# A change to a kernel

A Trainium2 kernel in raw Bass. Each change is traced through the code before it is run; then its result is given, and at the end why.

## The inputs

From the reference program:

~~~python
kernel_name = 'mk_cond_resid_d4_seqx_r4_e90b1c'
~~~

The reference program's inputs, by name, type and shape:

~~~text
x: float32 [128, 64, 1024]
itok_B_8_3872: int32 [128]
itok_B_0_15: int32 [128]
itok_B_6_15: int32 [128]
itok_B_0_2: int32 [128]
L0_cond_log_dt: float32 [64]
L0_cond_C: float32 [64, 64, 2]
L0_cond_log_A_real: float32 [64, 64]
L0_cond_A_imag: float32 [64, 64]
L0_cond_D: float32 [64]
L1_cond_weights: float32 [16, 64, 64]
L2_cond_base_weight: float32 [1024, 1024]
L2_cond_base_bias: float32 [1024]
L2_cond_lora_A_w: float32 [32, 16, 1024]
L2_cond_lora_B_w: float32 [32, 1024, 16]
L3_cond_W: float32 [1024, 1024]
L3_cond_lora_A: float32 [5, 1024, 32]
L3_cond_lora_B_w: float32 [1024, 32]
~~~

## The kernel

This version passes the check below. Parts that the changes do not touch are left out, as marked.

~~~python
import math
import concourse.bass as bass
from concourse import mybir
F32, F32R = mybir.dt.float32, mybir.dt.float32r
I32, U8 = mybir.dt.int32, mybir.dt.uint8
ALU = mybir.AluOpType
ACT = mybir.ActivationFunctionType
B, C, T = 128, 64, 1024
N = 64
P = 128
K8 = T // P
S1 = 16
A2N, R2 = 32, 16
L3N, R3 = 5, 32
AR, LR = A2N * R2, L3N * R3
G = 32
HB = T // 2
TILES = B // 2
KR = 2 * R2 + 2 * R3
KS = 2 * R2 + R3
KC = 2 * R2 + 2
ROUND = 1.5 * 2.0 ** 23
TWO_PI = 6.283184
LOG2E = 1.4426950408889634
LN2_HI, LN2_LO = 0.693145751953125, 1.4286068203094172e-06
QT = T // 4
TOEP = 3 * QT
TFOLD = 3 * QT - P
RAW0 = TOEP + TFOLD - T
LAYOUT_END = 229368
K4 = half_t = K8 // 2
WIDE = HB + KR
HALF = HB // 2
BLOCK = 2 * (4 * WIDE + 3 * HB)
M1, M2, M5, M4 = range(4)
M6, M7, M3 = range(3)
H_AT = (HB, 0, HB, 0)
D_AT = (0, KR, 0, KR)
def program(nc, x, steps, cond, adapter, labeler, log_dt, ssm_c, log_a_real, a_imag, ssm_d,
            mix_w, w2, bias2, lora2_a, lora2_b, w3, lora3_a, lora3_b, out):
    base = (nc.sbuf_base + 63) // 64 * 64
    def at(name, shape, dtype, offset):
        size = math.prod(shape[1:]) * mybir.dt.size(dtype)
        assert base + offset + size <= LAYOUT_END, (name, base + offset + size)
        return nc.alloc_sbuf_tensor_at(name, shape, dtype, offset=base + offset), (offset + size + 31) // 32 * 32
    def f(ap):
        return ap.bitcast(F32)
    weights, o_fixed = at("weights", [P, 4, BLOCK], F32R, 0)
    o_w = [4 * BLOCK * i for i in range(4)]
    def wide(i, half, m):
        start = (half * 4 + m) * WIDE
        return weights[:, i, start:start + WIDE]
    def plain(i, half, m):
        start = 8 * WIDE + (half * 3 + m) * HB
        return weights[:, i, start:start + HB]
    def quadrant(i, half, m):
        return wide(i, half, m)[:, D_AT[m]:D_AT[m] + HB]
# ... lines 58 to 85 left out
    def nat(name, cols, dtype=F32, parts=C):
        nonlocal o
        t, o = at(name, [parts, cols], dtype, o)
        return t
# ... lines 90 to 136 left out
    for name, to, shape, dtype in (("toep_raw0", toep_raw, [P, TOEP + TFOLD], F32), ("xt0", xt, [P, T], F32)):
# ... lines 138 to 142 left out
        for name, to, shape, dtype in (
                ("ut", ut, [P, 2, K8, P], F32R), ("dt", dt, [P, 2, 2, P], F32R), ("utf", utf, [P, 3, P], F32),
                ("toep", toep, [P, 2, TOEP + TFOLD], F32R), ("tri", tri, [P, P], F32)):
# ... lines 146 to 161 left out
    def place(name, shape, dtype=F32):
        nonlocal o
        t, o = at(name, shape, dtype, o)
        return t
# ... lines 166 to 170 left out
    def both(name, shape, dtype=F32):
        return [place(f"{name}{v}", shape, dtype) for v in range(2)]
# ... lines 173 to 179 left out
    psum = nc.alloc_psum_tensor("ps", [P, 4 * T], F32)
    ps = [psum[:, i * T:(i + 1) * T] for i in range(4)]
    kern_d = nc.dram_tensor("kern_d", [C, T + P], F32).ap()
    x1_d = nc.dram_tensor("x1_d", [B, C, T], F32).ap()
    b2_d = nc.dram_tensor("b2_d", [A2N, R2, 2, T], F32).ap()
    c_d = nc.dram_tensor("c_d", [AR + 1, LR], F32).ap()
    b3_d = nc.dram_tensor("b3_d", [R3, 2, T], F32).ap()
    row_d = nc.dram_tensor("row_d", [2, T], F32).ap()
    a2_d = nc.dram_tensor("a2_d", [A2N, P, K8 * R2], F32).ap()
    a3_d = nc.dram_tensor("a3_d", [L3N, P, K8 * R3], F32).ap()
    ORDER = [(f"t{i}", 1 + i % 3) for i in range(K8)] + [
# ... lines 191 to 193 left out
    J = {name: j for j, (name, _) in enumerate(ORDER)}
    JOBS = len(ORDER)
    BLOCKS = (0, 4, 1, 5, 2, 6, 3, 7)
    STAGED = [("d0", p2[0]), ("d4", p2[4])] + [(f"b2_{m}", b2raw[:, :, m * P:(m + 1) * P]) for m in range(3)] + [
        ("d1", p2[1]), ("d5", p2[5]), ("d2", p2[2]), ("d6", p2[6]), ("d3", p2_late[0]), ("d7", p2_late[1]), ("b2_3", b2raw3)]
    def target(name):
        return ps[ORDER[J[name]][1]]
    def done(name):
        return J[name] + 1
    def freed(name):
        return J[name] + 1 if J[name] < J["par"] else J[name]
    SMALL, LATER = 3, 8
    CONSTS = 7 + 12 + 1
# ... lines 207 to 233 left out
    def ready(eng, semaphore, value):
        if not isinstance(value, int) or value > 0:
            eng.wait_ge(semaphore, value)
# ... lines 237 to 247 left out
    GROUPS = C // 4
    toep_view = bass.AP(tensor=kern_d.tensor, offset=0, ap=[[T + P, C], [1, P], [1, T]])
    b2_rows = b2_d.rearrange("a r h t -> (a r) h t")
    with nc.Block() as block:
        @block.sync
        def _(sp):
            for to, of in ((logs[:, 0:N], log_a_real), (logs[:, N:N + 1], log_dt.unsqueeze(1)), (aim[:], a_imag)):
                sp.dma_start(to, of).then_inc(in_small, 16)
            def load_p2(to, i, landed):
                cols = slice(i * P, (i + 1) * P)
                sp.dma_start(to[:], w2.rearrange("(c p) t -> p c t", p=P)[:, :, cols]).then_inc(landed, 16)
# ... lines 259 to 297 left out
            def load_x(k, u):
                if not isinstance(k, int) or k > 0:
                    sp.wait_ge(x1_stored[u], 16 * k)
                sp.dma_start(xt[u][:], x[:, bass.ds(4 * k + u, 1), :].squeeze(1)).then_inc(x_in[u], 16)
            def load_toep(k, u):
                h = 4 * k + u
                ready(sp, toep_hi, h - 1)
                ready(sp, toep_lo, h - 1)
                ready(sp, dt_lo, h - 1)
                sp.dma_start(toep_raw[u % 2][:, RAW0:], toep_view[bass.ds(h, 1), :, :].squeeze(0)).then_inc(toep_in[u % 2], 16)
            def store_x1(k, u):
                sp.wait_ge(x1_ready, 4 * k + u + 1)
                sp.dma_start(x1_d[:, bass.ds(4 * k + u, 1), :].squeeze(1), xt[u][:]).then_inc(x1_stored[u], 16)
# ... lines 311 to 322 left out
            def channel(k, u, loads=True):
                if loads or u < 1:
                    load_toep(k + (u + 3) // 4, (u + 3) % 4)
                    load_x(k + (u + 3) // 4, (u + 3) % 4)
                store_x1(k, u)
# ... lines 328 to 340 left out
            sp.wait_ge(a3_stored, 16)
        @block.gpsimd
        def _(pool):
            made = [0]
            def const(ins):
                made[0] += 1
                ins.then_inc(consts, 1)
                pool.wait_ge(consts, made[0])
            const(nc.gpsimd.memset(ident[:], 0.0))
            const(nc.gpsimd.affine_select(ident[:], ident[:], pattern=[[-1, P]], base=0, channel_multiplier=1,
                                          compare_op=ALU.not_equal, fill=1.0))
            const(nc.gpsimd.iota(grid[:, 0, :], pattern=[[-G, G]], base=G * (G - 1), channel_multiplier=0,
                                 allow_small_or_imprecise_dtypes=True))
            const(nc.gpsimd.iota(grid[:, 1, :], pattern=[[-1, G]], base=G - 1, channel_multiplier=0,
                                 allow_small_or_imprecise_dtypes=True))
            const(nc.gpsimd.memset(last[:], 0.0))
            const(nc.gpsimd.affine_select(last[:], last[:], pattern=[[0, 1]], base=1 - G, channel_multiplier=1,
                                          compare_op=ALU.not_equal, fill=1.0))
            const(nc.gpsimd.memset(zero[:], 0.0))
            for half, turns3 in enumerate(((0.25, 0.5, 0.25), (0.5, 0.75, 0.0))):
                for j, turn in enumerate(turns3):
                    const(nc.gpsimd.memset(phase[64 * half:64 * half + 64, j:j + 1], turn))
                    const(nc.gpsimd.memset(phase[64 * half:64 * half + 64, 3 + j:4 + j], turn * TWO_PI))
            const(nc.gpsimd.iota(ramp[:], pattern=[[1, T]], base=0, channel_multiplier=0,
                                 allow_small_or_imprecise_dtypes=True))
            assert made[0] == CONSTS
            steps_done = [0]
            def link(ins):
                steps_done[0] += 1
                ins.then_inc(pchain, 1)
                pool.wait_ge(pchain, steps_done[0])
            tt = nc.gpsimd.tensor_tensor
            def stage_low(n):
                pool.wait_ge(staged_hi, n + 1)
                tt(staged[n % 2][:, 1], STAGED[n][1][:], f(staged[n % 2][:, 0]), ALU.subtract).then_inc(staged_lo, 1)
            def w3_identity(i):
                pool.wait_ge(in_w3[i], 16)
                block_of = w3_raw[:, i, i * P:(i + 1) * P]
                tt(block_of, block_of, ident[:], ALU.add).then_inc(w3_ready, 1)
            def p2_identity(to, i, landed):
                pool.wait_ge(landed, 16)
                tt(to[:, i, :], to[:, i, :], ident[:], ALU.add).then_inc(p2_ready, 1)
            for i in range(K8):
# ... lines 384 to 392 left out
            def across(j):
                return part[:, j, :].unsqueeze(2).to_broadcast([P, C, G])
            def steps_of(j):
                return grid[:, j, :].unsqueeze(1).to_broadcast([P, C, G])
            pool.wait_ge(part_ready, 1)
            pool.wait_ge(bias_ready, 1)
            pool.wait_ge(job_done, done("t7"))
            tt(fac_v[:], across(1), steps_of(0), ALU.mult).then_inc(fac_turns, 1)
            tt(fac_t[:], across(0), steps_of(0), ALU.mult).then_inc(fac_decay, 1)
            stage_low(2)
            pool.wait_ge(fac_exp, 1)
            pool.wait_ge(fac_sin, 1)
            link(tt(fac_u[:], fac_u[:], fac_t[:], ALU.mult))
            tt(fac_u[:], fac_u[:], across(2), ALU.mult).then_inc(fac_sum, 1)
            stage_low(3)
            pool.wait_ge(fac_arg, 2)
            tt(fac_v[:], across(1), steps_of(1), ALU.mult).then_inc(fac_turns, 1)
            pool.wait_ge(fac_mid, 1)
            tt(fac_t[:], across(0), steps_of(1), ALU.mult).then_inc(fac_decay, 1)
            for n in range(4, len(STAGED)):
# ... lines 413 to 416 left out
            def toep_low(k, u):
                h = 4 * k + u
                pool.wait_ge(toep_hi, h + 1)
                nc.gpsimd.tensor_tensor(toep[u % 2][:, 1, 0:T], toep_raw[u % 2][:, :RAW0 - 1:-1], f(toep[u % 2][:, 0, 0:T]),
                                        ALU.subtract).then_inc(toep_lo, 1)
            def fold(k, u):
                k, u = k + u // 4, u % 4
                pool.wait_ge(toep_in[u % 2], 32 * k + 16 * (u // 2) + 16)
                raw = toep_raw[u % 2]
                tt(raw[:, 0:RAW0], raw[:, RAW0:2 * RAW0], raw[:, RAW0 + QT:2 * RAW0 + QT], ALU.add).then_inc(fold_begun, 1)
                pool.wait_ge(fold_begun, 4 * k + u + 1)
                tt(raw[:, RAW0:TFOLD], raw[:, 2 * RAW0:RAW0 + TFOLD], raw[:, 2 * RAW0 + QT:RAW0 + TFOLD + QT], ALU.add).then_inc(folded, 1)
            def channel(k, u, ahead=True):
                toep_low(k, u)
                if ahead:
                    fold(k, u + 1)
            fold(0, 0)
            for u in range(4):
                channel(0, u)
            with pool.Fori(1, GROUPS - 1) as k:
                for u in range(4):
                    channel(k, u)
            for u in range(4):
                channel(GROUPS - 1, u, ahead=u < 3)
            pool.wait_ge(in_mix, 32)
            for half in range(2):
                rows = slice(C * half, C * half + C)
                link(tt(mix[rows], mix[rows], ident[rows, C * half:C * half + C].unsqueeze(1).to_broadcast([C, S1, C]), ALU.add))
        @block.scalar
        def _(act):
            copy = nc.scalar.activation
            def trig(to, scale, bias):
                nc.scalar.activation(to, to, ACT.Sin, scale=scale, bias=bias).then_inc(fac_sin, 1)
            for to, of in ((cri[:], ssm_c.rearrange("h n c -> h (n c)")), (lens_i[:], steps.unsqueeze(1)),
                           (dcol[:], ssm_d.unsqueeze(0).to_broadcast([G, C])),
                           (bias8[:], bias2.rearrange("(c p) -> c p", p=P)),
                           (index[:, 0:B], cond.unsqueeze(0)), (index[:, B:2 * B], adapter.unsqueeze(0)),
                           (index[:, 2 * B:3 * B], labeler.unsqueeze(0)),
                           (b3t[:], bias2.unsqueeze(0).to_broadcast([P, T]))):
                act.dma_start(to, of).then_inc(in_later, 16)
            def stage_high(n):
                name, of = STAGED[n]
                if name == "b2_3":
                    act.wait_ge(in_b2_3, 16 * K8)
                elif name[0] == "b":
                    act.wait_ge(in_b2, 16 * K8)
                else:
                    act.wait_ge(p2_ready, (1, 2, 0, 0, 0, 3, 4, 5, 6, 9, 10)[n])
                if n >= 2:
                    act.wait_ge(job_done, done(STAGED[n - 2][0]))
                copy(staged[n % 2][:, 0], of[:], ACT.Copy).then_inc(staged_hi, 1)
            def lower_high(i):
                act.wait_ge(job_done, done(f"d{i}"))
                copy(quadrant(i, 0, M1), target(f"d{i}")[:, 0:HB], ACT.Copy).then_inc(d_hi, 1)
            def upper_high(i):
                t = target(f"d{i + 4}")
                act.wait_ge(job_done, done(f"d{i + 4}"))
                copy(quadrant(i, 0, M2), t[:, 0:HB], ACT.Copy).then_inc(d_hi, 1)
                act.wait_ge(d_raw, 4 * i + 3)
                copy(plain(i, 0, M3), t[:, HB:T], ACT.Copy).then_inc(d_hi, 1)
                copy(quadrant(i, 0, M5), raw_m5[i][:], ACT.Copy).then_inc(d_hi, 1)
                copy(plain(i, 0, M6), raw_m6[i][:], ACT.Copy).then_inc(d_hi, 1)
                copy(plain(i, 0, M7), raw_m7[i][:], ACT.Copy).then_inc(d_hi, 1)
                act.wait_ge(d_raw, 4 * i + 4)
                copy(quadrant(i, 0, M4), raw_m4[i][:], ACT.Copy).then_inc(d_hi, 1)
            def b2_high(m, to):
                act.wait_ge(job_done, done(f"b2_{m}"))
                copy(to[:, 0], target(f"b2_{m}"), ACT.Copy).then_inc(b2_hi, 1)
# ... lines 485 to 561 left out
        def _(dve):
            count = [0]
            def link(ins):
                count[0] += 1
                ins.then_inc(chain, 1)
                dve.wait_ge(chain, count[0])
            tt, ts, stt = nc.vector.tensor_tensor, nc.vector.tensor_scalar, nc.vector.scalar_tensor_tensor
            def p3_low(i):
                dve.wait_ge(job_hi, i + 1)
                tt(p3[:, i, 1, :], target(f"t{i}"), f(p3[:, i, 0, :]), ALU.subtract).then_inc(job_free, 1)
            def exp_parts(z, k, r, q, two_k, ki):
                link(ts(k, z, LOG2E, ROUND, ALU.mult, ALU.add))
                link(ts(k, k, ROUND, -126.0, ALU.subtract, ALU.max))
                link(ts(k, k, 127.0, None, ALU.min))
                link(stt(r, k, -LN2_HI, z, ALU.mult, ALU.add))
                link(stt(r, k, -LN2_LO, r, ALU.mult, ALU.add))
                link(ts(q, r, 1.0 / 40320, None, ALU.mult))
                for n in (5040, 720, 120, 24, 6, 2, 1):
                    link(stt(q, q, 1.0 / n, r, ALU.add, ALU.mult))
                link(ts(ki, k, 127.0, None, ALU.add))
                link(ts(two_k.bitcast(I32), ki, 23, None, ALU.logical_shift_left))
# ... lines 583 to 626 left out
            def both(j):
                return p4[:, j, :, :]
            def twice(t):
                return t[:].unsqueeze(1).to_broadcast([C, 2, N])
# ... lines 631 to 643 left out
            def bias_products(first, end):
                for c in range(first, end):
                    link(nc.vector.tensor_tensor_reduce(out=waste[:], in0=w3_raw[:, c, :], in1=b3t[:], scale=1.0, scalar=0.0,
                                                        op0=ALU.mult, op1=ALU.add, accum_out=bias_p3[:, c:c + 1]))
# ... lines 648 to 654 left out
            nc.vector.memset(waste[:, 0:1], 0.0).then_inc(bias_ready, 1)
            def reduced(to, of, j):
                link(ts(to, of, phase[:, j:j + 1], ROUND, ALU.add, ALU.add))
                stt(to, to, ROUND, of, ALU.subtract, ALU.subtract).then_inc(fac_arg, 1)
            def lower_low(i):
                t = target(f"d{i}")
                dve.wait_ge(job_done, done(f"d{i}"))
                nc.vector.tensor_copy(raw_m7[i][:], t[:, HB:T]).then_inc(d_raw, 1)
                dve.wait_ge(d_hi, 7 * i + 1)
                tt(quadrant(i, 1, M1), t[:, 0:HB], f(quadrant(i, 0, M1)), ALU.subtract)
                dve.wait_ge(d_raw, 4 * i + 1)
                tt(raw_m5[i][:], raw_m7[i][:], t[:, 0:HB], ALU.subtract).then_inc(job_free, 1)
            def upper_low(i):
# ... lines 668 to 677 left out
                tt(plain(i, 1, M3), t[:, HB:T], f(plain(i, 0, M3)), ALU.subtract).then_inc(job_free, 1)
                for n, (low, raw, high) in enumerate(((quadrant(i, 1, M5), raw_m5[i][:], quadrant(i, 0, M5)),
                                                      (plain(i, 1, M6), raw_m6[i][:], plain(i, 0, M6)),
                                                      (plain(i, 1, M7), raw_m7[i][:], plain(i, 0, M7)),
                                                      (quadrant(i, 1, M4), raw_m4[i][:], quadrant(i, 0, M4)))):
                    dve.wait_ge(d_hi, 7 * i + 4 + n)
                    if n == 3:
                        dve.wait_ge(d_raw, 4 * i + 4)
                    tt(low, raw, f(high), ALU.subtract)
            def b2_low(m, to):
                dve.wait_ge(b2_hi, m + 1)
                tt(to[:, 1], target(f"b2_{m}"), f(to[:, 0]), ALU.subtract).then_inc(job_free, 1)
# ... lines 690 to 695 left out
            def across(j):
                return part[:, j, :].unsqueeze(2).to_broadcast([P, C, G])
# ... lines 698 to 761 left out
            def transposed_low(k, u):
                h = 4 * k + u
                dve.wait_ge(utf_ready, h + 1)
                tt(ut[u % 2][:, 1], ps[0].rearrange("p (i b) -> p i b", i=K8), f(ut[u % 2][:, 0]),
                   ALU.subtract).then_inc(ut_lo, 1)
                dve.wait_ge(toep_hi, h + 1)
                tt(toep[u % 2][:, 1, T:], toep_raw[u % 2][:, RAW0 - 1::-1], f(toep[u % 2][:, 0, T:]), ALU.subtract)
                ready(dve, dt_lo, h)
                tt(udiff[:], ps[0][:, 0:QT].rearrange("p (i b) -> p i b", i=2), utf[u % 2][:, 0:2], ALU.subtract).then_inc(diff_ready, 1)
                dve.wait_ge(dt_hi, h + 1)
                tt(dt[u % 2][:, 1], udiff[:], f(dt[u % 2][:, 0]), ALU.subtract).then_inc(dt_lo, 1)
# ... lines 773 to 786 left out
            def channel(k, u, ahead=True):
                if ahead:
                    transposed_low(k + (u + 1) // 4, (u + 1) % 4)
                masked(k, u)
# ... lines 791 to 800 left out
        def _(pe):
            mm = nc.tensor.matmul
            PASSES = ((0, 0), (0, 1), (1, 0))
            def job(name):
                j, to = J[name], ORDER[J[name]][1]
                users = [n for n, t in ORDER[:j] if t == to]
                if users and users[-1] == "par":
                    pe.wait_ge(part_ready, 1)
                elif users:
                    pe.wait_ge(job_free, freed(users[-1]))
                return ps[to]
            def over_chunks(out_ap, lhs, rhs):
                for i in range(K8):
                    ins = mm(out_ap, lhs(i), rhs(i), start=i == 0, stop=i == K8 - 1)
                return ins
# ... lines 816 to 829 left out
            def chunk_of(t, n, c):
                for half in range(2):
                    cols = slice(half * HB, (half + 1) * HB)
                    for a, b in PASSES:
                        ins = mm(t[:, cols], staged[n % 2][:, a, c, :], p3[:, c, b, cols],
                                 start=c == a == b == 0, stop=c == K8 - 1 and a == 1)
                return ins
            def transpose_w3(i):
                t = job(f"t{i}")
                pe.wait_ge(w3_ready, i + 1)
                for c in range(K8):
                    ins = nc.tensor.transpose(t[:, c * P:(c + 1) * P], w3_raw[:, c, i * P:(i + 1) * P], ident[:])
                ins.then_inc(job_done, 1)
# ... lines 843 to 851 left out
            def parameters():
                t = job("par")
                pe.wait_ge(base_ready, 1)
                pe.wait_ge(in_later, 16 * LATER)
                for q in range(4):
                    nc.tensor.transpose(t[:, q * C:(q + 1) * C], par[:, q * 2 * N:(q + 1) * 2 * N], ident[0:C, 0:C])
                nc.tensor.transpose(t[:, 4 * C:4 * C + K8], bias8[:], ident[0:K8, 0:K8]).then_inc(job_done, 1)
# ... lines 859 to 880 left out
                ins = mm(t[0:1, c * P:(c + 1) * P], bias_p3[:, c:c + 1], ident[:], start=True, stop=True)
            ins.then_inc(job_done, 1)
            t = job("b3")
            pe.wait_ge(in_b3, 16)
            for c in range(K8):
                ins = nc.tensor.transpose(t[0:R3, c * P:(c + 1) * P], b3_raw[:, c, :], ident[:])
            ins.then_inc(job_done, 1)
            pe.wait_ge(factors, 1)
            for q in range(2):
                t = job(f"k{q}")
                for h in range(C // 2):
                    c = q * C // 2 + h
                    ins = mm(t[0:G, h * G:(h + 1) * G], fac_u[:, c, :], fac_v[:, c, :], start=True, stop=True)
                ins.then_inc(job_done, 1)
            pe.wait_ge(in_la, 16)
            for q in range(4):
                t = job(f"la{q}")
                for i in range(2 * q, 2 * q + 2):
                    for c in range(AR // P):
                        to = i % 2 * HB + c * P
                        ins = nc.tensor.transpose(t[:, to:to + P], lora_a_raw[:, c, i * P:(i + 1) * P], ident[:])
                ins.then_inc(job_done, 1)
            for name in ("d1", "d5", "d2", "d6", "d3", "d7"):
                split_job(name)
            def transpose_x(k, u):
                h = 4 * k + u
                pe.wait_ge(x_in[u], 16 * k + 16)
                ready(pe, ut_lo, h)
                ready(pe, diff_ready, h)
                for i in range(K8):
                    ins = nc.tensor.transpose(ps[0][:, i * P:(i + 1) * P], xt[u][:, i * P:(i + 1) * P], ident[:])
                ins.then_inc(ut_ps, 1)
            def convolve(k, u):
                h = 4 * k + u
                pe.wait_ge(toep_lo, h + 1)
                pe.wait_ge(dt_lo, h + 1)
                pe.wait_ge(tri_ready, h + 1)
                ready(pe, x1_ready, h - 1)
                y, xs, ds, tp = ps[2 + u % 2], ut[u % 2], dt[u % 2], toep[u % 2]
                shared = ps[1][:, (u % 2) * HB:(u % 2) * HB + QT]
                for i in range(2):
                    for a, b in PASSES:
                        at_col = HB - i * P
                        mm(shared, ds[:, a, i, :], tp[:, b, at_col:at_col + QT],
                           start=i == a == b == 0, stop=i == a == 1)
                for half in range(2):
                    for i in range(half_t - 1):
                        for a, b in PASSES:
                            mm(y[:, half * HB + i * P:(half + 1) * HB], xs[:, a, half * half_t + i, :], tp[:, b, 0:HB - i * P],
                               start=i == a == b == 0, stop=False)
                    mm(y[:, (half + 1) * HB - P:(half + 1) * HB], utf[u % 2][:, 1 + half, :], tri[u % 2][:],
                       start=False, stop=half == 0)
                for i in range(half_t):
                    to = HB if i >= 2 else HB + QT
                    at_col = TOEP + HB - i * P - P
                    for a, b in PASSES:
                        ins = mm(y[:, to:to + QT], xs[:, a, i, :], tp[:, b, at_col:at_col + QT],
                                 start=False, stop=i == half_t - 1 and a == 1)
                ins.then_inc(conv_done, 1)
            t = job("b2_3")
            n = stages.index("b2_3")
            pe.wait_ge(staged_lo, n + 1)
            for c in range(K8):
                ins = chunk_of(t, n, c)
                if c == P3_PART - 1:
                    ins.then_inc(p3_part, 1)
                    pe.wait_ge(job_free, freed("d6"))
                    transpose_x(0, 0)
            ins.then_inc(job_done, 1)
            def channel(k, u, ahead=True):
                if ahead:
                    transpose_x(k + (u + 1) // 4, (u + 1) % 4)
                if isinstance(k, int) and k == 0:
                    pe.wait_ge(job_free, freed(("d7", "b2_3")[u % 2]))
                convolve(k, u)
            for u in range(4):
                channel(0, u)
            with pe.Fori(1, GROUPS - 1) as k:
                for u in range(4):
                    channel(k, u)
            for u in range(4):
                channel(GROUPS - 1, u, ahead=u < 3)
    acc = psum[:].rearrange("p (k c) -> p k c", k=8)
    LEFT, RIGHT = slice(0, HALF), slice(HALF, HB)
    S_OWN, PS_SHARED, P_OWN, V_OWN, RV_SHARED, R_OWN, SMALL_BANK, MIX_BANK = range(8)
    of_p, of_s = acc[:, PS_SHARED:P_OWN + 1, LEFT], acc[:, S_OWN:PS_SHARED + 1, RIGHT]
    of_r, of_v = acc[:, RV_SHARED:R_OWN + 1, LEFT], acc[:, V_OWN:RV_SHARED + 1, RIGHT]
    H_END, H_FRONT = slice(HALF, HALF + KR), slice(HALF - KR, HALF)
    x1_landed = [sem(f"x1_landed{v}") for v in range(2)]
    tab_landed = [sem(f"tab_landed{v}") for v in range(2)]
    c_landed = [sem(f"c_landed{v}") for v in range(2)]
    stack_landed = [sem(f"stack_landed{v}") for v in range(2)]
    y_stored = [sem(f"y_stored{v}") for v in range(2)]
    rows_landed = sem("rows_landed")
    gathered = [sem(f"gathered{v}") for v in range(2)]
    dfixed, gfixed, c_fixed = sem("dfixed"), sem("gfixed"), sem("c_fixed")
    mixed, quarter_read = sem("mixed"), sem("quarter_read")
    a11_lo, s1_raw, s1_hi, s1_lo, a22_lo, a12_lo = (sem(f"x_{n}") for n in ("a11_lo", "s1_raw", "s1_hi", "s1_lo", "a22_lo", "a12_lo"))
    s_raw, s_hi, s2_lo, s4_lo, s3_lo = (sem(f"x_{n}") for n in ("s_raw", "s_hi", "s2_lo", "s4_lo", "s3_lo"))
    diffed = sem("diffed")
    h_hi, h_lo = [sem(f"h_hi{v}") for v in range(2)], [sem(f"h_lo{v}") for v in range(2)]
    m1_done, m5_done, m2_done, m4_done, lr11_done, m7_done, rv_done, p_done = (
        sem(f"{n}_done") for n in ("m1", "m5", "m2", "m4", "lr11", "m7", "rv", "p"))
    p_copied, r_copied, u2_copied, u3_copied = (sem(f"{n}_copied") for n in ("p", "r", "u2", "u3"))
    h_part, hrow_ready, turned, hc_ready, adapted, hs_hi, hs_lo = (
        sem(n) for n in ("h_part", "hrow_ready", "turned", "hc_ready", "adapted", "hs_hi", "hs_lo"))
    y11_added, y12_added, y22_added, y21_added = (sem(f"{n}_added") for n in ("y11", "y12", "y22", "y21"))
    PAIRS = TILES // 2
    c_adapters = c_d[0:AR].rearrange("(a r) c -> a r c", r=R2)
    x1_rows = x1_d.rearrange("(n b) c t -> n (b c) t", b=2)
    out_rows = out.rearrange("(n b) c t -> n (b c) t", b=2)
    H3 = slice(R2, R2 + R3)
    def over_pairs(eng, body):
        body(0, False)
        with eng.Fori(1, PAIRS - 1) as n:
            body(n, False)
        body(PAIRS - 1, True)
    def h_table(half, m):
        start = (half * 4 + m) * WIDE + H_AT[m]
        cols = weights[:, :, start:start + KR]
        two = cols.rearrange("p i (s r) -> p i s r", r=R2)[:, :, 0::KR // R2 - 1, :]
        return two, cols[:, :, R2:R2 + 2 * R3].rearrange("p i (b r) -> p i b r", b=2)
    def tables(v, part_of):
        chunks = slice(part_of * K4, part_of * K4 + K4)
        return tab2[v][:, :, chunks].rearrange("p b c r -> p c b r"), tab3[v][:, :, chunks].rearrange("p b c r -> p c b r")
    def products_of(v):
        return ((M1, 0), (M2, 1)) if v == 0 else ((M5, 0), (M4, 1))
    def ids(eng, n, v, base_of):
        limit = A2N if base_of == B else L3N
        return [eng.value_load(index[0:1, bass.ds(4 * n + 2 * v + base_of + b, 1)], min_val=0, max_val=limit - 1) for b in range(2)]
    def load_tables(eng, v, a, l):
        for b in range(2):
            eng.dma_start(tab2[v][:, b].rearrange("p c r -> p (c r)"), a2_d[bass.ds(a[b], 1)].squeeze(0)).then_inc(tab_landed[v], 16)
            eng.dma_start(tab3[v][:, b].rearrange("p c r -> p (c r)"), a3_d[bass.ds(l[b], 1)].squeeze(0)).then_inc(tab_landed[v], 16)
    def halves(ap):
        return ap.rearrange("p (k c) -> p k c", k=2)
    with nc.Block() as block:
        @block.sync
        def _(sp):
            def load_x1(n, v):
                sp.dma_start(x1_in[v][:], x1_rows[bass.ds(2 * n + v, 1)].squeeze(0)).then_inc(x1_landed[v], 16)
            def load_c(v, a, l):
                for b in range(2):
                    rows = slice(b * (R2 + R3), b * (R2 + R3) + R2)
                    cols = bass.ds(l[b] * R3, R3)
                    sp.dma_start(c_gath[v][rows, H3], c_adapters[bass.ds(a[b], 1), :, cols].squeeze(0)).then_inc(c_landed[v], 16)
                    sp.dma_start(c_gath[v][KS + b:KS + b + 1, H3], c_d[AR:AR + 1, cols]).then_inc(c_landed[v], 16)
            def load_stack(v, a):
                for b in range(2):
                    row = b * (R2 + R3)
                    sp.dma_start(f(stack[v][row:row + R2]), b2_d[bass.ds(a[b], 1)].squeeze(0)).then_inc(stack_landed[v], 16)
                    sp.dma_start(f(stack[v][KS + row:KS + row + R2, 0]),
                                 b2_d[bass.ds(a[b], 1), :, 0, :].squeeze(0)).then_inc(stack_landed[v], 16)
            for v in range(2):
                load_x1(0, v)
            a, l = [None] * 2, [None] * 2
            a[0], l[0] = ids(sp, 0, 0, B), ids(sp, 0, 0, 2 * B)
            load_tables(sp, 0, a[0], l[0])
            a[1], l[1] = ids(sp, 0, 1, B), ids(sp, 0, 1, 2 * B)
            sp.wait_ge(c_fixed, 2)
            for v in range(2):
                load_c(v, a[v], l[v])
                load_stack(v, a[v])
                for to, of in ((stack[v][H3], b3_d), (stack[v][KS + R2:KS + R2 + R3, 0], b3_d[:, 0]), (stack[v][KS:KS + 2, 1], row_d)):
                    sp.dma_start(f(to), of).then_inc(rows_landed, 16)
            def pair(n, last_one):
                if last_one:
                    return
                sp.wait_ge(mixed, 4 * n + 4)
                for v in range(2):
                    load_x1(n + 1, v)
                a, l = [ids(sp, n + 1, v, B) for v in range(2)], [ids(sp, n + 1, v, 2 * B) for v in range(2)]
                for v in range(2):
                    sp.wait_ge(h_lo[v], n + 1)
                    load_tables(sp, v, a[v], l[v])
                sp.wait_ge(adapted, 2 * n + 2)
                for v in range(2):
                    load_c(v, a[v], l[v])
                sp.wait_ge(p_done, n + 1)
                for v in range(2):
                    load_stack(v, a[v])
            over_pairs(sp, pair)
        @block.gpsimd
        def _(pool):
            for v in range(2):
                nc.gpsimd.memset(m_gath[v][:], 0.0).then_inc(gfixed, 1)
                nc.gpsimd.tensor_copy(c_gath[v][:], ident[:]).then_inc(gfixed, 1)
            pool.wait_ge(gfixed, 4)
            def gather(n, v):
                for b in range(2):
                    s = pool.value_load(index[0:1, bass.ds(4 * n + 2 * v + b, 1)], min_val=0, max_val=S1 - 1)
                    rows = slice(b * C, (b + 1) * C)
                    ins = nc.gpsimd.tensor_copy(m_gath[v][rows, b * C:(b + 1) * C], mix[rows, bass.ds(s, 1), :].squeeze(1))
                ins.then_inc(gathered[v], 1)
                pool.wait_ge(gathered[v], n + 1)
            for v in range(2):
                nc.gpsimd.memset(c_gath[v][:, KS:P], 0.0).then_inc(c_fixed, 1)
            pool.wait_ge(c_fixed, 2)
            gather(0, 0)
            gather(0, 1)
            def pair(n, last_one):
                if not last_one:
                    pool.wait_ge(mixed, 4 * n + 4)
                    for v in range(2):
                        gather(n + 1, v)
            over_pairs(pool, pair)
        @block.scalar
        def _(act):
            copy = nc.scalar.activation
            mixing = acc[:, MIX_BANK, :].rearrange("p (i m) -> p i m", i=K4)
            def take(n, q, raw, operand=None):
                act.wait_ge(mixed, 4 * n + q + 1)
                ins = copy(raw[:], mixing, ACT.Copy)
                if operand is not None:
                    ins = copy(operand[:, 0], mixing, ACT.Copy)
                ins.then_inc(quarter_read, 1)
            def h_high(n, v):
                act.wait_ge(tab_landed[v], 64 * n + 64)
                if v == 1:
                    act.wait_ge(diffed, 2 * n + 2)
                for m, part_of in products_of(v):
                    for to, of in zip(h_table(0, m), tables(v, part_of)):
                        ins = copy(to, of, ACT.Copy)
                ins.then_inc(h_hi[v], 1)
            def s1_high(n):
                act.wait_ge(s1_raw, n + 1)
                copy(xs1[:, 0], s1[:], ACT.Copy).then_inc(s1_hi, 1)
            load_tables(act, 1, ids(act, 0, 1, B), ids(act, 0, 1, 2 * B))
            take(0, 0, a11, xa11)
            take(0, 1, a21)
            take(0, 2, a22, xa22)
            h_high(0, 0)
            s1_high(0)
            h_high(0, 1)
            take(0, 3, a12, xa12)
            def pair(n, last_one):
                act.wait_ge(s_raw, 3 * n + 1)
                copy(xs2[:, 0], s2[:], ACT.Copy).then_inc(s_hi, 1)
                act.wait_ge(s_raw, 3 * n + 2)
                copy(xs4[:, 0], s4[:], ACT.Copy).then_inc(s_hi, 1)
                act.wait_ge(m1_done, n + 1)
                ready(act, y_stored[0], 16 * n)
                copy(halves(y_out[0][:, 0:HB]), of_p, ACT.Copy).then_inc(p_copied, 1)
                act.wait_ge(s_raw, 3 * n + 3)
                copy(xs3[:, 0], s3[:], ACT.Copy).then_inc(s_hi, 1)
                act.wait_ge(m5_done, n + 1)
                ready(act, y_stored[1], 16 * n)
                copy(halves(y_out[1][:, HB:T]), of_r, ACT.Copy).then_inc(r_copied, 1)
                if not last_one:
                    take(n + 1, 0, a11, xa11)
                act.wait_ge(lr11_done, n + 1)
                copy(halves(y_out[0][:, HB:T]), of_p, ACT.Copy).then_inc(u2_copied, 1)
                if not last_one:
                    take(n + 1, 1, a21)
                    h_high(n + 1, 0)
                    h_high(n + 1, 1)
                    act.wait_ge(a22_lo, n + 1)
                    take(n + 1, 2, a22, xa22)
                    s1_high(n + 1)
                act.wait_ge(m7_done, n + 1)
                copy(halves(y_out[1][:, 0:HB]), of_p, ACT.Copy).then_inc(u3_copied, 1)
                if not last_one:
                    take(n + 1, 3, a12, xa12)
                act.wait_ge(y12_added, n + 1)
                act.dma_start(out_rows[bass.ds(2 * n, 1)].squeeze(0), y_out[0][:]).then_inc(y_stored[0], 16)
                act.wait_ge(y21_added, n + 1)
                act.dma_start(out_rows[bass.ds(2 * n + 1, 1)].squeeze(0), y_out[1][:]).then_inc(y_stored[1], 16)
            over_pairs(act, pair)
            for v in range(2):
                act.wait_ge(y_stored[v], 16 * PAIRS)
        @block.vector
        def _(dve):
            tt = nc.vector.tensor_tensor
            made = [0]
            def fix(ins):
                made[0] += 1
                ins.then_inc(dfixed, 1)
                dve.wait_ge(dfixed, made[0])
            for v in range(2):
                fix(nc.vector.memset(hrow[v][:], 0.0))
                fix(nc.vector.memset(hc[v][:], 0.0))
                for b in range(2):
                    fix(nc.vector.tensor_copy(hc[v][KS:KS + 2, b * C:(b + 1) * C],
                                              ident[KS:KS + 2, KS + b:KS + b + 1].to_broadcast([2, C])))
                fix(nc.vector.memset(f(hs[v][KS:KS + 2, 1]), 1.0))
            def difference(n):
                dve.wait_ge(tab_landed[1], 64 * n + 64)
                for t in (tab2[1], tab3[1]):
                    tt(t[:, :, K4:K8], t[:, :, K4:K8], t[:, :, 0:K4], ALU.subtract).then_inc(diffed, 1)
            def h_low(n, v):
                dve.wait_ge(h_hi[v], n + 1)
                if v == 1:
                    dve.wait_ge(diffed, 2 * n + 2)
                for m, part_of in products_of(v):
                    for to, high, of in zip(h_table(1, m), h_table(0, m), tables(v, part_of)):
                        ins = tt(to, of, f(high), ALU.subtract)
                ins.then_inc(h_lo[v], 1)
            def first_low(n):
                dve.wait_ge(quarter_read, 4 * n + 1)
                tt(xa11[:, 1], a11[:], f(xa11[:, 0]), ALU.subtract).then_inc(a11_lo, 1)
            def sums(n):
                dve.wait_ge(quarter_read, 4 * n + 3)
                tt(s1[:], a21[:], a22[:], ALU.add).then_inc(s1_raw, 1)
                tt(xa22[:, 1], a22[:], f(xa22[:, 0]), ALU.subtract).then_inc(a22_lo, 1)
                dve.wait_ge(s1_hi, n + 1)
                dve.wait_ge(s1_raw, n + 1)
                tt(xs1[:, 1], s1[:], f(xs1[:, 0]), ALU.subtract).then_inc(s1_lo, 1)
            def h_rows(n, v):
                own, other = ((P_OWN, H_END), (S_OWN, H_FRONT)) if v == 0 else ((R_OWN, H_END), (V_OWN, H_FRONT))
                parts = []
                for b in range(2):
                    rows, cols = slice(b * C, (b + 1) * C), slice(b * R2, b * R2 + R2 + R3)
                    parts.append((hrow[v][rows, cols], rows, slice(b * (R2 + R3), (b + 1) * (R2 + R3))))
                first, second = acc[:, own[0], own[1]], acc[:, other[0], other[1]]
                for b, (to, rows, cols) in enumerate(parts):
                    ins = nc.vector.tensor_copy(to, first[rows, cols])
                ins.then_inc(h_part, 1)
                dve.wait_ge(h_part, 2 * n + v + 1)
                for to, rows, cols in parts:
                    ins = tt(to, to, second[rows, cols], ALU.add)
                ins.then_inc(hrow_ready, 1)
            def h_columns(n, v):
                dve.wait_ge(turned, 2 * n + v + 1)
                nc.vector.tensor_copy(hc[v][0:KS], acc[0:KS, SMALL_BANK, 0:P]).then_inc(hc_ready, 1)
            def h_stack(n, v):
                low = acc[0:KS, SMALL_BANK, P:2 * P]
                dve.wait_ge(adapted, 2 * n + v + 1)
                nc.vector.tensor_copy(hs[v][0:KS], low.unsqueeze(1).to_broadcast([KS, 2, P])).then_inc(hs_hi, 1)
                dve.wait_ge(hs_hi, 2 * n + v + 1)
                tt(hs[v][KS:P, 0], low, f(hs[v][0:KS, 0]), ALU.subtract).then_inc(hs_lo, 1)
            first_low(0)
            difference(0)
            sums(0)
            h_low(0, 0)
            h_low(0, 1)
            def pair(n, last_one):
                dve.wait_ge(s1_raw, n + 1)
                dve.wait_ge(quarter_read, 4 * n + 4)
                tt(s2[:], s1[:], a11[:], ALU.subtract).then_inc(s_raw, 1)
                tt(xa12[:, 1], a12[:], f(xa12[:, 0]), ALU.subtract).then_inc(a12_lo, 1)
                dve.wait_ge(s_raw, 3 * n + 1)
                tt(s4[:], a12[:], s2[:], ALU.subtract).then_inc(s_raw, 1)
                tt(s3[:], a11[:], a21[:], ALU.subtract).then_inc(s_raw, 1)
                dve.wait_ge(s_hi, 3 * n + 1)
                tt(xs2[:, 1], s2[:], f(xs2[:, 0]), ALU.subtract).then_inc(s2_lo, 1)
                dve.wait_ge(s_hi, 3 * n + 2)
                dve.wait_ge(s_raw, 3 * n + 3)
                tt(xs4[:, 1], s4[:], f(xs4[:, 0]), ALU.subtract).then_inc(s4_lo, 1)
                dve.wait_ge(s_hi, 3 * n + 3)
                tt(xs3[:, 1], s3[:], f(xs3[:, 0]), ALU.subtract).then_inc(s3_lo, 1)
                dve.wait_ge(m2_done, n + 1)
                h_rows(n, 0)
                h_columns(n, 0)
                dve.wait_ge(m4_done, n + 1)
                h_rows(n, 1)
                h_stack(n, 0)
                h_columns(n, 1)
                if not last_one:
                    first_low(n + 1)
                h_stack(n, 1)
                dve.wait_ge(u2_copied, n + 1)
                tt(halves(y_out[0][:, 0:HB]), halves(y_out[0][:, 0:HB]), of_s, ALU.add).then_inc(y11_added, 1)
                if not last_one:
                    difference(n + 1)
                    h_low(n + 1, 0)
                    h_low(n + 1, 1)
                    sums(n + 1)
                dve.wait_ge(rv_done, n + 1)
                tt(halves(y_out[0][:, HB:T]), halves(y_out[0][:, HB:T]), of_r, ALU.add).then_inc(y12_added, 1)
                dve.wait_ge(p_done, n + 1)
                tt(halves(y_out[1][:, HB:T]), halves(y_out[1][:, HB:T]), of_p, ALU.add).then_inc(y22_added, 1)
                tt(halves(y_out[1][:, 0:HB]), halves(y_out[1][:, 0:HB]), of_v, ALU.add).then_inc(y21_added, 1)
            over_pairs(dve, pair)
        @block.tensor
        def _(pe):
            mm = nc.tensor.matmul
            PASSES = ((0, 0), (0, 1), (1, 0))
            QUARTERS = ((0, 0), (1, 0), (1, 1), (0, 1))
            def quarter(n, q):
                v, half = QUARTERS[q]
                if half == 0:
                    pe.wait_ge(x1_landed[v], 16 * n + 16)
                    pe.wait_ge(gathered[v], n + 1)
                ready(pe, quarter_read, 4 * n + q)
                for i in range(K4):
                    c = half * K4 + i
                    ins = mm(acc[:, MIX_BANK, i * P:(i + 1) * P], x1_in[v][:, c * P:(c + 1) * P], m_gath[v][:], start=True, stop=True)
                ins.then_inc(mixed, 1)
            def turn(n, v):
                pe.wait_ge(hrow_ready, 2 * n + v + 1)
                ready(pe, hs_lo, 2 * n + v)
                nc.tensor.transpose(acc[:, SMALL_BANK, 0:P], hrow[v][:], ident[:]).then_inc(turned, 1)
            def adapters(n, v):
                pe.wait_ge(c_landed[v], 64 * n + 64)
                pe.wait_ge(hc_ready, 2 * n + v + 1)
                mm(acc[:, SMALL_BANK, P:2 * P], c_gath[v][:], hc[v][:], start=True, stop=True).then_inc(adapted, 1)
            def product(operand, m, shared, own, chunks, is_wide):
                for i in chunks:
                    for a, b in PASSES:
                        first, end = i == a == b == 0, i == K4 - 1 and a == 1
                        x_part = operand[:, a, i, :]
                        if not is_wide:
                            w = plain(i, b, m)
                            left, right = (acc[:, shared, LEFT], w[:, LEFT]), (acc[:, own, LEFT], w[:, RIGHT])
                        elif H_AT[m]:
                            w = wide(i, b, m)
                            left, right = (acc[:, shared, LEFT], w[:, LEFT]), (acc[:, own, 0:HALF + KR], w[:, HALF:WIDE])
                        else:
                            w = wide(i, b, m)
                            left = acc[:, own, HALF - KR:HB], w[:, 0:HALF + KR]
                            right = acc[:, shared, RIGHT], w[:, HALF + KR:WIDE]
                        mm(left[0], x_part, left[1], start=first and is_wide, stop=end, skip_group_check=True)
                        ins = mm(right[0], x_part, right[1], start=first and is_wide and H_AT[m] > 0, stop=end,
                                 skip_group_check=True)
                return ins
            def low_rank(v, col, left, right):
                for j, rows in ((0, P), (1, KS + 2)):
                    mm(left, hs[v][0:rows, j, :], stack[v][0:rows, j, col:col + HALF], start=False, stop=j == 1,
                       skip_group_check=True)
                    ins = mm(right, hs[v][0:rows, j, :], stack[v][0:rows, j, col + HALF:col + HB], start=False, stop=j == 1,
                       skip_group_check=True)
                return ins
            ALL, FRONT, BACK = range(K4), range(K4 // 2), range(K4 // 2, K4)
            for q in range(4):
                quarter(0, q)
            def pair(n, last_one):
                pe.wait_ge(a11_lo, n + 1)
                pe.wait_ge(h_lo[0], n + 1)
                ready(pe, y22_added, n)
                product(xa11, M1, PS_SHARED, P_OWN, ALL, True).then_inc(m1_done, 1)
                pe.wait_ge(s1_lo, n + 1)
                pe.wait_ge(h_lo[1], n + 1)
                ready(pe, y21_added, n)
                product(xs1, M5, RV_SHARED, R_OWN, ALL, True).then_inc(m5_done, 1)
                pe.wait_ge(a12_lo, n + 1)
                pe.wait_ge(p_copied, n + 1)
                product(xa12, M2, PS_SHARED, S_OWN, ALL, True).then_inc(m2_done, 1)
                pe.wait_ge(a22_lo, n + 1)
                pe.wait_ge(r_copied, n + 1)
                product(xa22, M4, RV_SHARED, V_OWN, FRONT, True)
                turn(n, 0)
                product(xa22, M4, RV_SHARED, V_OWN, BACK, True).then_inc(m4_done, 1)
                adapters(n, 0)
                if not last_one:
                    quarter(n + 1, 0)
                pe.wait_ge(s2_lo, n + 1)
                product(xs2, M6, PS_SHARED, P_OWN, FRONT, False)
                turn(n, 1)
                product(xs2, M6, PS_SHARED, P_OWN, BACK, False)
                pe.wait_ge(hs_lo, 2 * n + 1)
                pe.wait_ge(stack_landed[0], 64 * n + 64)
                if isinstance(n, int) and n == 0:
                    pe.wait_ge(rows_landed, 16 * 6)
                low_rank(0, 0, acc[:, S_OWN, RIGHT], acc[:, PS_SHARED, RIGHT]).then_inc(lr11_done, 1)
                adapters(n, 1)
                if not last_one:
                    quarter(n + 1, 1)
                pe.wait_ge(s4_lo, n + 1)
                product(xs4, M3, RV_SHARED, R_OWN, ALL, False)
                if not last_one:
                    quarter(n + 1, 2)
                pe.wait_ge(s3_lo, n + 1)
                pe.wait_ge(y11_added, n + 1)
                product(xs3, M7, PS_SHARED, P_OWN, ALL, False).then_inc(m7_done, 1)
                low_rank(0, HB, acc[:, RV_SHARED, LEFT], acc[:, R_OWN, LEFT])
                pe.wait_ge(hs_lo, 2 * n + 2)
                pe.wait_ge(stack_landed[1], 64 * n + 64)
                low_rank(1, 0, acc[:, V_OWN, RIGHT], acc[:, RV_SHARED, RIGHT]).then_inc(rv_done, 1)
                pe.wait_ge(u3_copied, n + 1)
                low_rank(1, HB, acc[:, PS_SHARED, LEFT], acc[:, P_OWN, LEFT]).then_inc(p_done, 1)
                if not last_one:
                    quarter(n + 1, 3)
            over_pairs(pe, pair)
_INS = ["x", "itok_B_8_3872", "itok_B_0_15", "itok_B_6_15", "itok_B_0_2", "L0_cond_log_dt", "L0_cond_C",
        "L0_cond_log_A_real", "L0_cond_A_imag", "L0_cond_D", "L1_cond_weights", "L2_cond_base_weight",
        "L2_cond_base_bias", "L2_cond_lora_A_w", "L2_cond_lora_B_w", "L3_cond_W", "L3_cond_lora_A", "L3_cond_lora_B_w"]
def kernel(**inputs):
    import numpy as np
    from concourse import bacc
    from concourse.bass_utils import run_bass_kernel_spmd
    nc = bacc.Bacc("TRN2", target_bir_lowering=False, num_devices=1, dynamic_dma_scratch_size=1024)
    arrays, args = {}, []
    for name in _INS:
        a = np.ascontiguousarray(inputs[name])
        arrays[f"in_{name}"] = a
        args.append(nc.dram_tensor(f"in_{name}", a.shape, mybir.dt.from_np(a.dtype), kind="ExternalInput").ap())
    args.append(nc.dram_tensor("out_0", (B, C, T), F32, kind="ExternalOutput").ap())
    program(nc, *args)
    r = run_bass_kernel_spmd(nc, [arrays], core_ids=[0])
    return r.results[0]["out_0"]
~~~

## The check

Each version is built for the chip and then run in the instruction-level simulator with its race detector on. The run must end, and the outputs must be finite and agree with the reference within bounds. A version can fail by a data race, a semaphore race, a deadlock, NaN or inf, wrong values, a read of memory that it has not written, or a refusal by the build. The simulator fills memory that was never written with NaN and refuses most reads of bytes that still belong to an earlier tile.

## Change 1, to the kernel above

~~~diff
--- before.py
+++ after.py
@@ -1078,11 +1078,24 @@
             pool.wait_ge(c_fixed, 2)
             gather(0, 0)
             gather(0, 1)
+            def h_low(n, v):
+                pool.wait_ge(h_hi[v], n + 1)
+                if v == 1:
+                    pool.wait_ge(diffed, 2 * n + 2)
+                for m, part_of in products_of(v):
+                    for to, high, of in zip(h_table(1, m), h_table(0, m), tables(v, part_of)):
+                        ins = nc.gpsimd.tensor_tensor(to, of, f(high), ALU.subtract)
+                ins.then_inc(h_lo[v], 1)
+                pool.wait_ge(h_lo[v], n + 1)
+            h_low(0, 0)
+            h_low(0, 1)
             def pair(n, last_one):
                 if not last_one:
                     pool.wait_ge(mixed, 4 * n + 4)
                     for v in range(2):
                         gather(n + 1, v)
+                    for v in range(2):
+                        h_low(n + 1, v)
             over_pairs(pool, pair)
         @block.scalar
         def _(act):
@@ -1167,14 +1180,6 @@
                 dve.wait_ge(tab_landed[1], 64 * n + 64)
                 for t in (tab2[1], tab3[1]):
                     tt(t[:, :, K4:K8], t[:, :, K4:K8], t[:, :, 0:K4], ALU.subtract).then_inc(diffed, 1)
-            def h_low(n, v):
-                dve.wait_ge(h_hi[v], n + 1)
-                if v == 1:
-                    dve.wait_ge(diffed, 2 * n + 2)
-                for m, part_of in products_of(v):
-                    for to, high, of in zip(h_table(1, m), h_table(0, m), tables(v, part_of)):
-                        ins = tt(to, of, f(high), ALU.subtract)
-                ins.then_inc(h_lo[v], 1)
             def first_low(n):
                 dve.wait_ge(quarter_read, 4 * n + 1)
                 tt(xa11[:, 1], a11[:], f(xa11[:, 0]), ALU.subtract).then_inc(a11_lo, 1)
@@ -1211,8 +1216,6 @@
             first_low(0)
             difference(0)
             sums(0)
-            h_low(0, 0)
-            h_low(0, 1)
             def pair(n, last_one):
                 dve.wait_ge(s1_raw, n + 1)
                 dve.wait_ge(quarter_read, 4 * n + 4)
@@ -1242,8 +1245,6 @@
                 tt(halves(y_out[0][:, 0:HB]), halves(y_out[0][:, 0:HB]), of_s, ALU.add).then_inc(y11_added, 1)
                 if not last_one:
                     difference(n + 1)
-                    h_low(n + 1, 0)
-                    h_low(n + 1, 1)
                     sums(n + 1)
                 dve.wait_ge(rv_done, n + 1)
                 tt(halves(y_out[0][:, HB:T]), halves(y_out[0][:, HB:T]), of_r, ALU.add).then_inc(y12_added, 1)
~~~

### Trace

1. The diff, by hunk.
- Hunk 1 (GpSimd, second block): adds `h_low(n, v)` with four `nc.gpsimd.tensor_tensor` per call and a trailing `pool.wait_ge(h_lo[v], n + 1)`. It is called for (0,0) and (0,1), and for `n + 1` after the gathers. It touches `h_hi`, `diffed`, `h_lo`, `tab2`, `tab3` and the H columns of `weights`.
- Hunk 2: removes VectorE's `h_low` with its waits on `h_hi[v]` and `diffed`.
- Hunk 3: removes the two VectorE prologue calls.
- Hunk 4: removes the two VectorE calls between `difference(n + 1)` and `sums(n + 1)`.

2. Operands. `weights` is SBUF, `[P, 4, BLOCK]` F32R. The tables are DMA targets, so they are not PSUM; their declarations are left out. `two` is [128,4,2,16] and the second view is [128,4,2,32]. In the first block GpSimd already writes `toep[u % 2][:, 1, 0:T]`, an F32R tensor, and reads `f(...)` of its high half. The Trainium skill does not say how many free dims a GpSimd `tensor_tensor` takes. No printed line refuses it.

3. The new instructions' reads and writes on GpSimd.
- The high half is written by ScalarE `h_high`, which ends `ins.then_inc(h_hi[v], 1)`, and GpSimd waits for `h_hi[v] >= n + 1`.
- The tables are covered through ScalarE's `tab_landed[v]` wait, and for v=1 by `diffed >= 2n+2`.
- The four instructions write disjoint columns (M1/M2, or M5/M4).
- PE's earlier reads of the low columns are ordered first. ScalarE runs `h_high(n + 1, ·)` after `act.wait_ge(lr11_done, n + 1)`, and all four wide products are issued before that `low_rank`. The Trainium skill, "TensorE: Matmul & The Clock Gate", states that matmuls complete in program order.
- The reload `load_tables` and PE's products wait on `h_lo[v] >= n + 1`.
- All operands span 128 partitions, so each Q7 core stays on its own lanes.

These accesses are ordered.

4. Is there a cycle? GpSimd in pair 0 waits `mixed >= 4`, gathers pair 1, then waits `h_hi[0] >= 2`.
- ScalarE reaches `h_high(1, 0)` after `take(1, 1)`, which needs `mixed >= 6`. That needs `gathered[1] >= 2`, given before the `h_low` calls.
- `tab_landed[0] >= 128` needs SP's `h_lo[0] >= 1`, given in the prologue.
- `diffed >= 4` comes from `difference(1)`, which needs only `u2_copied >= 1` and the tables.

PAIRS = 32. At n=15 the waits are `mixed >= 64` and `h_hi >= 17`. At n=30 they are `mixed >= 124` and `h_hi >= 32`, and the last trip does nothing. `h_lo` reaches 32, which is PE's final wait. The counts agree and no cycle forms.

5. The waits that left VectorE: `h_hi[0] >= n+2`, `h_hi[1] >= n+2` and `diffed >= 2n+4` in pair n. Did later VectorE lines depend on them? The next call is `sums(n + 1)`, which waits `quarter_read >= 4n+7`. That increment comes from `take(n + 1, 2, ...)`, which ScalarE issues after both `h_high` calls. The Trainium skill, "PSUM — Partial Sum Buffer", states that ScalarE's queue is strict FIFO, so VectorE still learns of the `h_high` copies in the loop. In the prologue, pair 0's `quarter_read >= 4` comes from `take(0, 3)`, which follows `h_high(0, 1)`. The in-place `difference` writes precede the table reload through `diffed`, GpSimd, `h_lo[1]` and SP.

6. What did VectorE's `h_lo` increments order for their waiters? Before the change, `pe.wait_ge(h_lo[0], n + 1)` also carried earlier VectorE work. PE's first product in pair n is preceded by `ready(pe, y22_added, n)`, the second by `ready(pe, y21_added, n)`. Both are incremented at the end of VectorE's previous pair, later than the old `h_low`, so the reads of P_OWN, S_OWN, R_OWN and V_OWN in `h_rows` remain covered. At n=0 these waits are skipped. The prologue `fix` memsets of `hrow`, `hc` and `hs` precede `first_low(0)`, and PE waits `a11_lo >= 1`. SP's table reload needs only the table readers: ScalarE (before `h_hi`), GpSimd, and `difference`. Each is chained into `h_lo`.

7. PSUM timing. The shift could let VectorE read a bank alongside another engine. Its later reads, `of_r`, `of_p` and `of_v`, wait on `rv_done` and `p_done`. `p_done` follows `u3_copied`, ScalarE's last read of `of_p`. `sums` touches only SBUF. No bank pairing changes.

8. Semaphores. Each `h_lo[v]` has one incrementer, GpSimd, which waits for its own increment before going on. The next increment needs `h_hi[v]` one higher, and that needs the tables SP issues after its own `h_lo[v]` wait. For PE's wait at n+1, the increment to n+2 follows `lr11_done`, which PE gives after that wait. `diffed` moves in pairs. The next pair needs `tab_landed[1]`, which comes after `h_lo[1]`, which comes after GpSimd's `diffed` wait. Each wait has a single increment that can meet it.

9. Weighing. The arithmetic is the same fp32 subtraction on another engine. The riskiest new access is GpSimd's overwrite of the low H columns while PE might still read them. It is closed by `act.wait_ge(lr11_done, n + 1)` ahead of `h_high`, and then `pool.wait_ge(h_hi[v], n + 1)`. The open risk is the builder's treatment of the four-dimensional F32R output on GpSimd. The forecast is a pass.

Verdict before the run: it passes the check (chance of passing: 85 in 100).

### Result

The version passed the check. It also gave the right result on a Trainium2 chip.

## Why change 1 passed

A near version failed with a data race:

~~~text
RaceCondition: Serialization hazard (Pool instruction with Q7 core 4 reading SBUF partitions 64-79 then Pool instruction with Q7 core 0 reading SBUF partitions 64-79): the earlier instruction is Pool instruction #273 and engine Pool is only synchronized with Pool instructions through #265 when the current instruction issues; two Q7 cores both reading, or both writing, the same 16 SBUF partitions at the same time can corrupt data and hang the Pool engine (seen on trn2 hardware). Make the Pool engine wait for the earlier instruction's completion before it issues the current one.
Earlier instruction:
[cut]
~~~

From that version to this one:

~~~diff
--- before.py
+++ after.py
@@ -1087,4 +1087,5 @@
                         ins = nc.gpsimd.tensor_tensor(to, of, f(high), ALU.subtract)
                 ins.then_inc(h_lo[v], 1)
+                pool.wait_ge(h_lo[v], n + 1)
             h_low(0, 0)
             h_low(0, 1)
~~~

The weak place is the order among GpSimd's own instructions. The `h_low` subtractions span 128 partitions, so core 4 reads partitions 64-79. The next Pool work is `gather(n + 1, v)`, whose b=1 copy reads `mix[rows, ...]` from partition 64. That is likely the message's core 0 read; the pair is cut. The ids fit: #273 lies eight past #265, and two `h_low` calls issue eight instructions.

`pool.wait_ge(mixed, 4 * n + 4)` does not order them. `mixed` reaches 4 in the prologue with no `h_lo` wait. It reaches 8 with PE having waited only for `h_lo >= 1`, while `h_low(1, 1)` gives 2. The trailing `pool.wait_ge(h_lo[v], n + 1)` holds GpSimd until the subtractions complete. In the kernel before change 1 the same `gather` followed only Pool work already waited for through `c_fixed` and `gathered[v]`.

The rule comes from the message: two Q7 cores must not read, or write, the same 16 partitions at once. The Trainium skill, "GPSIMD Engine Reference", says consecutive Pool instructions are no barrier between cores. The near version on a chip: not run.

The trace in hindsight. The pass was reached without the deciding cause. Step 8 treated `pool.wait_ge(h_lo[v], n + 1)` only as semaphore counting, and step 9 ranked another access riskiest. Step 3's "each Q7 core stays on its own lanes" holds among the `h_low` instructions, but the following `gather` copy from partition 64 went unchecked.

Step 4 is false in "needs only `u2_copied >= 1` and the tables": VectorE first also waits `m2_done >= 1`, `m4_done >= 1`, `quarter_read >= 5` and `adapted >= 2`; no cycle results. Its counts (6, 128, 64, 17, 124, 32) hold.

Step 2 placed the tables outside PSUM from their use as DMA targets, since their declarations are left out. The build and the chip run settle its doubt about the free dims and step 9's about the four-dimensional F32R output.

To carry over. When work moves onto GpSimd, compare each new instruction's partition range with its Pool neighbours, including the first ones of the next loop trip. Where one spans 128 partitions and a later one starts at partition 64, look for a Pool wait on the earlier one's completion between them, even when both only read.
